# A change to a kernel

A Trainium2 kernel in raw Bass. Each change is traced through the code before it is run; then its result is given, and at the end why.

## The inputs

The reference program's inputs, by name, type and shape:

~~~text
x: float32 [4096, 128]
adj: float32 [4096, 4096]
L0_gnn_W: float32 [128, 128]
L0_gnn_B: float32 [128]
L1_gnn_gat_W: float32 [3, 128, 128]
L1_gnn_gat_a: float32 [3, 256, 1]
L1_gnn_edge_Wih: float32 [384, 128]
L1_gnn_edge_Whh: float32 [384, 128]
L1_gnn_edge_bih: float32 [384]
L1_gnn_edge_bhh: float32 [384]
L1_gnn_node_Wih: float32 [384, 128]
L1_gnn_node_Whh: float32 [384, 128]
L1_gnn_node_bih: float32 [384]
L1_gnn_node_bhh: float32 [384]
~~~

## The kernel

This version passes the check below. Parts that the changes do not touch are left out, as marked.

~~~python
from contextlib import ExitStack
import concourse.bass as bass
from concourse import mybir
F32 = mybir.dt.float32
BF16 = mybir.dt.bfloat16
FP8 = mybir.dt.float8e4
U32 = mybir.dt.uint32
I32 = mybir.dt.int32
U8 = mybir.dt.uint8
ALU = mybir.AluOpType
ACT = mybir.ActivationFunctionType
AX = mybir.AxisListType.X
P = 128
N = 4096
NT = N // P
SEG = 4
SEGW = N // SEG
CAND = 8 * SEG
SLOTS = 16
CHUNKS = 5
# ... lines 21 to 23 left out
RKEY, RROW, RSLOT, RVAL = 0, 1, 2, 3
REC = 4
RECS = REC * CHUNKS + 1
HEADS = 3
ROW = P + 3
# ... lines 29 to 31 left out
class Chain:
# ... lines 33 to 42 left out
    def link(self, ins):
        self.mark(ins)
        self.wait()
# ... lines 46 to 73 left out
def build(nc, d, out):
    x_d, adj_d = d["x"], d["adj"]
    table_d = nc.dram_tensor("node_table", (N, ROW), F32).ap()
    logit_d = nc.dram_tensor("logit_rows", (2 * HEADS, N), F32).ap()
    root = ExitStack()
    with root:
        def sb(name, shape, dt, ctx=root):
            return ctx.enter_context(nc.sbuf_tensor(name, shape, dt))
        def ps(name, shape, dt, ctx=root):
            return ctx.enter_context(nc.psum_tensor(name, shape, dt))
# ... lines 84 to 95 left out
        m["before"] = sb("before", [P, P], F32)
# ... lines 97 to 105 left out
        m["maskT"] = sb("maskT", [P, NT, N], U8)
# ... lines 107 to 114 left out
        with ExitStack() as ctx:
            w = first_norm(nc, root, ctx, sb, ps, sem, m, d, table_d)
        unfit = nc.values_load(m["flag"][0:1, 0:1], min_val=0, max_val=1)
        with nc.If(unfit != 0):
            with ExitStack() as ctx:
                logits_dense(nc, ctx, sb, ps, sem, m, w, adj_d, logit_d)
            with ExitStack() as ctx:
                attention_dense(nc, ctx, sb, ps, sem, m, w, adj_d, table_d, logit_d, out)
        with nc.Else():
            with ExitStack() as ctx:
                logits(nc, ctx, sb, ps, sem, m, w, table_d)
            with ExitStack() as ctx:
                attention(nc, ctx, sb, ps, sem, m, w, table_d, out)
def constants(nc, ctx, sb, sem, m):
# ... lines 129 to 136 left out
    def _(pool):
        pool.iota(oi[:, :], pattern=[[0, 1]], base=0, channel_multiplier=1)
        pool.iota(ii[:, :], pattern=[[1, EDGES]], base=0, channel_multiplier=0)
        pool.iota(ei[:, :], pattern=[[P, CHUNKS]], base=1, channel_multiplier=1)
        pool.iota(si[:, :].rearrange("p (g e) -> p g e", e=8), pattern=[[SEGW, SEG], [0, 8]], base=1,
                  channel_multiplier=0).then_inc(s_iota, 1)
# ... lines 143 to 148 left out
        for t, op, fill in (("ident", ALU.not_equal, 1.0), ("identb", ALU.not_equal, 1.0),
                            ("offdiag", ALU.not_equal, 0.0)):
            pool.affine_select(out=m[t][:, :], in_=m[t][:, :], compare_op=op, fill=fill, base=0,
                               pattern=[[-1, P]], channel_multiplier=1)
        pool.affine_select(out=m["before"][:, :], in_=m["before"][:, :], compare_op=ALU.is_gt, fill=0.0,
                           base=0, pattern=[[1, P]], channel_multiplier=-1)
    @block.vector
    def _(dve):
# ... lines 157 to 162 left out
        dve.tensor_scalar(m["halves"][:, :], m["iota"][:, 0:SLOTS], 0.5, None, ALU.mult)
def extract(nc, ctx, sb, ps, sem, m, x_d, adj_d):
    A = sb("A", [P, 2, N], F32, ctx)
    sg = sb("sg", [P, 2, SEGW], BF16, ctx)
    G = sb("G", [P, 2, CHUNKS, P], F32, ctx)
    S = sb("S", [P, 2, CHUNKS + 1, P], F32, ctx)
# ... lines 169 to 239 left out
    def _(pool):
        def clear(t, b, h):
# ... lines 242 to 246 left out
            pool.tensor_tensor(dtmp[:, b, :], blk, m["ident"][:, :], ALU.mult)
            pool.tensor_tensor(blk, blk, m["offdiag"][:, :], ALU.mult).then_inc(s_off, 1)
        def step(t, b, h):
            if not early(t, 2):
# ... lines 251 to 254 left out
                pool.tensor_scalar(S[:, b, CHUNKS, :], m["ident"][:, :], wt[:, b, CHUNKS:CHUNKS + 1], None, ALU.mult)
                for c in range(CHUNKS):
                    at = RROW * CHUNKS + c
                    last = pool.tensor_scalar(S[:, b, c, :], m["iota"][:, 0:P], rec[:, b, at:at + 1],
                                              wt[:, b, c:c + 1], ALU.is_equal, ALU.mult)
# ... lines 260 to 280 left out
    def _(dve):
        ch = Chain(dve, s_v)
        def step(t, b, h):
# ... lines 284 to 286 left out
            top, key, rank = (pay[:, b, at:at + CAND] for at in (VAL, KEY, RANK))
# ... lines 288 to 298 left out
            if weighed:
# ... lines 300 to 303 left out
                dve.scalar_tensor_tensor(wt[:, b, :], z[:, b, :], 1.0, e[:, b, :], ALU.is_lt, ALU.mult)\
# ... lines 305 to 323 left out
            if scanned:
                ch.link(dve.tensor_scalar(there[:, :], top, 0.0, None, ALU.is_gt))
# ... lines 326 to 329 left out
            if packed:
                ch.wait()
                ch.link(dve.tensor_tensor(kv[:, :, :, :], ed[:, :, KEY:KEY + 2 * CAND].rearrange(
                    "p c (g q) -> p c g q", g=2), spread(eo[:, :, :], 2, [P, CHUNKS, 2, CAND]), ALU.mult))
# ... lines 334 to 339 left out
            if packed:
                dve.tensor_scalar(idx[:, a, :], recs[:, RKEY, :], -1.0, 0.0, ALU.add, ALU.max).then_inc(s_idx, 1)
                ch.mark(dve.tensor_scalar(z[:, a, :], values, 0.0, 2.0, ALU.is_equal, ALU.mult))
                dve.tensor_copy(m["rec_all"][:, t - 1, :], rec[:, a, :])
            if scanned:
                dve.tensor_tensor(rank, posf[:, :], there[:, :], ALU.mult)
# ... lines 346 to 349 left out
            if scanned:
# ... lines 351 to 354 left out
                dve.tensor_scalar(less[:, :], psB[:, 0:1], -1.0, 0.5, ALU.mult, ALU.add)
                ch.mark(dve.tensor_scalar(half[:, :], cnt[:, :], 0.5, None, ALU.mult))
# ... lines 357 to 360 left out
            if scanned:
                dve.scalar_tensor_tensor(middle[:, :], half[:, :], -1.0, less[:, :], ALU.mult, ALU.add)\
# ... lines 363 to 374 left out
            if packed:
                dve.tensor_tensor(q[:, a, :], q[:, a, :], q[:, a, :], ALU.mult).then_inc(s_q, 1)
            if scanned:
# ... lines 378 to 381 left out
                dve.tensor_tensor(key, posf[:, :], there[:, :], ALU.mult).then_inc(s_pay, 1)
        ch.link(dve.memset(zero[:, :], 0.0))
        dve.tensor_copy(pay[:, 0, OWN:OWN + 1], m["own"][:, :])
        ch.link(dve.tensor_copy(pay[:, 1, OWN:OWN + 1], m["own"][:, :]))
# ... lines 386 to 389 left out
        ch.link(dve.tensor_reduce(sgs[:, :], m["signs"][:, :, :], AX, ALU.add))
        dve.tensor_tensor(bad[:, 0, :], sgs[:, :], m["cnt"][:, :], ALU.not_equal)
        dve.tensor_scalar(bad[:, 1, :], m["cnt"][:, :], float(SLOTS), None, ALU.is_gt)
        dve.tensor_scalar(bad[:, 2, :], m["ends"][:, :], float(EDGES), None, ALU.is_gt)
        ch.link(dve.tensor_scalar(bad[:, 3, :], m["full"][:, :], 0.0, None, ALU.is_gt))
# ... lines 395 to 399 left out
    def _(act):
        def signs(t, b, h):
            act.wait_ge(s_off, t + 1)
            act.sem_inc(s_ga, 1)
            act.activation(dsum[:, :], dtmp[:, b, :], ACT.Copy, accum_out=rec[:, b, RECS - 1:RECS])\
# ... lines 405 to 413 left out
        def keep(t, g):
# ... lines 415 to 418 left out
            act.activation(m["maskT"][:, 8 * g:8 * g + 8, bass.ds(t * P, P)],
                           psT[:, g % 2, :].rearrange("p (j i) -> p j i", i=P), ACT.Copy,
# ... lines 421 to 425 left out
        def keep_sum(t, b):
            act.wait_ge(s_sum, t + 1)
            act.sem_inc(s_ga, 1)
            act.activation(m["wsum"][:, bass.ds(t, 1)], psY[:, b, P:P + 1], ACT.Copy)
            act.activation(m["yT"][:, t, :], psY[:, b, 0:P], ACT.Copy).then_inc(s_y, 1)
# ... lines 431 to 493 left out
def first_norm(nc, root, ctx, sb, ps, sem, m, d, table_d):
# ... lines 495 to 518 left out
    parts = sb("bias_parts", [8, 3, P], BF16, ctx)
# ... lines 520 to 570 left out
    def _(sp):
# ... lines 572 to 579 left out
        def store(g, b, h):
            sp.wait_ge(s_h, g + 1)
            sp.sem_inc(s_gs, 1)
            sp.dma_start(rows_of(table_d, g), hb[:, b, :, :]).then_inc(s_tab[b], 16)
# ... lines 584 to 587 left out
    def _(pool):
# ... lines 589 to 602 left out
        pool.dma_start(bias_d.rearrange("j (q c) -> q j c", c=P), parts[:, :, :]).then_inc(s_bd, 16)
# ... lines 604 to 607 left out
    def _(act):
        def fetch(g, b, h):
# ... lines 610 to 612 left out
            act.activation(yb[:, b, :, :], m["yT"][:, bass.ds(g * FOUR, FOUR), :], ACT.Copy).then_inc(s_yb, 1)
        all_groups(act, fetch)
        def copy(g, b, h):
# ... lines 616 to 619 left out
            act.activation(hT[:, b, :, :], psM[:, b, :, :], ACT.Copy).then_inc(s_htc, 1)
# ... lines 621 to 661 left out
        def step(g, b, h):
            turn(g, b)
            if not early(g, 1):
                values(g - 1, 1 - b)
        all_groups(pe, step)
        values(NG - 1, 1)
    @block.vector
    def _(dve):
        ch = Chain(dve, s_ch)
        dve.memset(bi[:, :], 0.0)
        dve.memset(bh[:, :], 0.0).then_inc(s_zero, 1)
        dve.memset(w["ones3"][:, :], 1.0)
        dve.wait_ge(s_w0, 32)
        def biased(g, b, h):
            dve.wait_ge(s_x[b], 16 * (h + 1))
            dve.sem_inc(s_gv, 1)
            for j in range(FOUR):
                row = H[:, g * FOUR + j, :]
                last = dve.scalar_tensor_tensor(row, B0[:, :], m["wsum"][:, bass.ds(g * FOUR + j, 1)], row,
                                                ALU.mult, ALU.add)
            last.then_inc(s_xb, 1)
        def rows(g, b, h, last_one=False):
            ch.restart()
            dve.wait_ge(s_xb, g + 1)
            dve.wait_ge(s_mm, g + 1)
            dve.sem_inc(s_gv, 1)
            four = H[:, bass.ds(g * FOUR, FOUR), :]
            ch.mark(dve.tensor_tensor(four, psM[:, b, :, :], four, ALU.add))
            if not last_one:
                biased(g + 1, 1 - b, h + b)
            ch.wait()
            dve.sem_inc(s_pre, 1)
            for j in range(FOUR):
                last = dve.bn_stats(st[:, j, :], w["H"][:, g * FOUR + j, :])
            ch.link(last)
            for j in range(FOUR):
                last = dve.bn_aggr(mv[:, j, :], st[:, j, :])
            ch.link(last)
            dve.tensor_copy(w["mv"][:, bass.ds(g * FOUR, FOUR), :], mv[:, :, :])
            dve.tensor_scalar(w["rstd"][:, bass.ds(g * FOUR, FOUR)], mv[:, :, 1], EPS, None, ALU.add)\
                .then_inc(s_var, 1)
        biased(0, 0, 0)
        rows(0, 0, 0)
        rows(1, 1, 0)
        with dve.Fori(1, NG // 2 - 1) as i:
            rows(2 * i, 0, i)
            rows(2 * i + 1, 1, i)
        rows(NG - 2, 0, NG // 2 - 1)
        rows(NG - 1, 1, NG // 2 - 1, last_one=True)
        dve.wait_ge(s_t, 1)
        dve.tensor_copy(a6T[:, :], pa)
        dve.tensor_copy(gwT[:, :, :], pg[:, 0:3 * P].rearrange("p (k c) -> p k c", k=HEADS)).then_inc(s_c, 1)
        bias = Chain(dve, s_bc)
        dve.wait_ge(s_bl, 16 * len(bias_loads))
        bias.link(dve.tensor_tensor(bi[:, :], bi[:, :], bh[:, :], ALU.add))
        for j in range(3):
            bias.link(dve.tensor_copy(parts[:, j, :], bi[:, :]))
            if j < 2:
                bias.link(dve.tensor_tensor(bi[:, :], bi[:, :], parts[:, j, :], ALU.subtract))
        dve.sem_inc(s_b, 1)
        dve.wait_ge(s_o, 1)
        dve.tensor_copy(WA[:, :].rearrange("p (g k) -> p k g", g=2),
                        pwa.rearrange("p (k g) -> p k g", g=2)).then_inc(s_wac, 1)
        dve.wait_ge(s_sd, NG)
        def normalise(g, b, h):
            if not early(g, 2):
                dve.wait_ge(s_tab[b], 16 * h)
                dve.wait_ge(s_ht, g - 1)
                dve.sem_inc(s_gv, 1)
            for j in range(FOUR):
                t = g * FOUR + j
                last = dve.tensor_scalar(hb[:, b, j, :], w["H"][:, t, :], w["mv"][:, t, 0:1],
                                         w["rstd"][:, bass.ds(t, 1)], ALU.subtract, ALU.mult)
            last.then_inc(s_h, 1)
        all_groups(dve, normalise)
        for i, (_, key, j) in enumerate(names):
            dve.tensor_copy(w[key][:, j, :], pw[:, i, 0:3 * P])
        dve.wait_ge(s_v, NG)
        dve.tensor_copy(w["V"][:, :, :], psV)
    return w
# ... lines 742 to 769 stand in the diff
            ch.link(dve.tensor_copy(part, rest[:, :, :]))
# ... lines 771 to 806 stand in the diff
        n = 4
        for x in shape:
            n *= x
        ap = region[:, at[0]:at[0] + n].bitcast(dt)
        at[0] += n
        assert at[0] <= region.shape[1]
        if len(shape) == 2:
            return ap.rearrange("p (a b) -> p a b", b=shape[1])
        if len(shape) == 3:
            return ap.rearrange("p (a b c) -> p a b c", b=shape[1], c=shape[2])
        if len(shape) == 4:
            return ap.rearrange("p (a b c e) -> p a b c e", b=shape[1], c=shape[2], e=shape[3])
        return ap
    return place
class Gru:
    def __init__(self, tag, ctx, place, ps, sem, m, w, hb, supT, s_h, s_supc):
        self.m, self.w, self.hb, self.supT = m, w, hb, supT
        self.s_h, self.s_supc = s_h, s_supc
        self.s_gv, self.s_gp, self.s_ga, self.s_gt, self.s_gs = m["gates"]
        bufs = 2 if tag == "" else 1
        self.hT = place(bufs, P)
        self.nsT = place(bufs, P)
        self.g1 = place(bufs, 2, 2 * P)
        self.nn = place(bufs, 2, P)
        self.nt = place(bufs, 2, P)
        self.df = place(2, P)
        self.oo = place(P)
        self.st = place(6)
        self.mv = place(bufs, 2)
        self.root = place(bufs, 1)
        bank = ps("psHN" + tag, [P, 2, P], F32, ctx)
        self.psH, self.psN = bank[:, 0, :], bank[:, 1, :]
        self.psG = ps("psG" + tag, [P, bufs, 2, 4 * P], F32, ctx)
        self.s_ht = sem("s_ht3" + tag, ctx)
        self.s_htc = sem("s_htc3" + tag, ctx)
        self.s_ns = sem("s_ns" + tag, ctx)
        self.s_nsc = sem("s_nsc" + tag, ctx)
        self.s_gru = sem("s_gru" + tag, ctx)
        self.s_g1 = sem("s_g1" + tag, ctx)
        self.s_nn = sem("s_nn" + tag, ctx)
        self.s_nt = sem("s_nt" + tag, ctx)
        self.s_res = sem("s_res" + tag, ctx)
        self.s_var = sem("s_var3" + tag, ctx)
        self.s_root = sem("s_root" + tag, ctx)
        self.s_out = sem("s_rows" + tag, ctx)
    def turn_h(self, pe, t, b, landed):
        pe.wait_ge(self.s_h[b], landed)
        if not (isinstance(t, int) and t < 1):
            pe.wait_ge(self.s_nsc, t)
        pe.sem_inc(self.s_gt, 1)
        pe.transpose(self.psH, self.hb[:, b, :], self.m["ident"][:, :]).then_inc(self.s_ht, 1)
    def copy_h(self, act, t, b):
        act.wait_ge(self.s_ht, t + 1)
        act.sem_inc(self.s_ga, 1)
        act.activation(self.hT[:, b, :], self.psH, ACT.Copy).then_inc(self.s_htc, 1)
    def support(self, pe, t, b):
        pe.wait_ge(self.s_supc, t + 1)
        pe.wait_ge(self.s_htc, t + 1)
        pe.sem_inc(self.s_gt, 1)
        for k in range(HEADS):
            last = pe.matmul(self.psN, self.w["gatW"][:, k, :], self.supT[:, b, k + 1, :],
                             start=(k == 0), stop=(k == HEADS - 1))
        last.then_inc(self.s_ns, 1)
    def copy_support(self, act, t, b):
        act.wait_ge(self.s_ns, t + 1)
        act.sem_inc(self.s_ga, 1)
        act.activation(self.nsT[:, b, :], self.psN, ACT.Copy, scale=1.0 / HEADS).then_inc(self.s_nsc, 1)
    def from_h(self, pe, t, b, read=None):
        w, psG = self.w, self.psG[:, b]
        if read is not None:
            pe.wait_ge(self.s_nn, read)
        pe.wait_ge(self.s_htc, t + 1)
        pe.sem_inc(self.s_gt, 1)
        for j in range(2):
            pe.matmul(psG[:, j, :], w["ones3"][:, :], w["bias3"][:, j, :], start=True, stop=False)
            pe.matmul(psG[:, j, 0:2 * P], self.hT[:, b, :], w["hh"][:, j, 0:2 * P], start=False, stop=False)
            pe.matmul(psG[:, j, 3 * P:4 * P], self.hT[:, b, :], w["hh"][:, j, 2 * P:3 * P],
                      start=False, stop=False)
    def from_supports(self, pe, t, b):
        pe.wait_ge(self.s_nsc, t + 1)
# ... lines 887 to 899 left out
    def n_input(self, dve, ch, t, b, part):
        nn, psG = self.nn[:, b], self.psG[:, b]
        if part == 0:
            dve.wait_ge(self.s_g1, t + 1)
            dve.sem_inc(self.s_gv, 1)
            ch.mark(dve.scalar_tensor_tensor(nn[:, :, :], self.g1[:, b, :, 0:P], 1.0, psG[:, :, 3 * P:4 * P],
                                             ALU.add, ALU.mult))
        elif part == 1:
            ch.wait()
            dve.scalar_tensor_tensor(nn[:, :, :], nn[:, :, :], 0.5, psG[:, :, 2 * P:3 * P],
                                     ALU.mult, ALU.add).then_inc(self.s_nn, 1)
    def blend(self, dve, ch, t, b, landed, part):
# ... lines 912 to 920 left out
        if part == 1:
            ch.mark(dve.scalar_tensor_tensor(df[:, :, :], g1[:, :, P:2 * P], 1.0, df[:, :, :], ALU.add, ALU.mult))
        elif part == 2:
            ch.mark(dve.scalar_tensor_tensor(df[:, :, :], df[:, :, :], 0.5, nt[:, :, :], ALU.mult, ALU.add))
        elif part == 3:
            ch.mark(dve.tensor_tensor(oo[:, :], df[:, 0, :], df[:, 1, :], ALU.add))
        elif part == 4:
            ch.mark(dve.scalar_tensor_tensor(w["H"][:, t, :], oo[:, :], m["rec_all"][:, t, RECS - 1:RECS],
                                             hb[:, b, :], ALU.mult, ALU.add))
# ... lines 930 to 941 left out
    def normalise(self, dve, t, b):
        dve.wait_ge(self.s_root, t + 1)
        dve.sem_inc(self.s_gv, 1)
        dve.tensor_scalar(self.w["H"][:, t, :], self.w["H"][:, t, :], self.mv[:, b, 0:1], self.root[:, b, :],
                          ALU.subtract, ALU.mult).then_inc(self.s_out, 1)
def attention(nc, ctx, sb, ps, sem, m, w, table_d, out):
    place = carve(m["maskT"][:, :, :].rearrange("p a b -> p (a b)"))
# ... lines 949 to 953 left out
    S = place(2, C, K4 * P)
# ... lines 955 to 971 left out
    psL = ps("psL3", [P, HEADS * SLOTS], F32, ctx)
# ... lines 973 to 977 left out
    (s_rec, s_hot, s_eo, s_l, s_lgt, s_p, s_pn, s_pe, s_coef, s_sup, s_supc,
# ... lines 979 to 984 left out
    def _(sp):
        def store(g):
            sp.wait_ge(gru.s_out, 4 * g + 4)
# ... lines 988 to 990 left out
        def step(t, q, h):
            if not over(t, NT):
# ... lines 993 to 995 left out
                sp.dma_start(hb[:, q % 2, :], table_d[bass.ds(t * P, P), 0:P]).then_inc(s_h[q % 2], 16)
# ... lines 997 to 1002 left out
    def _(pool):
        def gather(t, q, h):
# ... lines 1005 to 1015 left out
            for c in range(C):
                pool.indirect_dma_start(G[:, q, c, :], None, table_d[:, :],
# ... lines 1018 to 1025 left out
    def _(dve):
        ch = Chain(dve, s_ch)
        def list_edges(t, q):
# ... lines 1029 to 1031 left out
            ch.link(dve.tensor_copy(recs[:, q, :], m["rec_all"][:, t, :]))
            dve.tensor_scalar(idx[:, q, :], rec[:, q, RKEY, :], -1.0, 0.0, ALU.add, ALU.max).then_inc(s_rec, 1)
        def list_rows(t, q, b, part):
            if part == 0:
                dve.tensor_copy(rows[:, b, 1:2], m["ends"][:, bass.ds(t, 1)])
                ch.mark(dve.tensor_scalar(rows[:, b, 2:3], m["cnt"][:, bass.ds(t, 1)], 0.5, None, ALU.mult))
# ... lines 1038 to 1045 left out
            elif part == 2:
                ch.mark(dve.tensor_scalar(nb[:, b, :], nb[:, b, :], -1.0, BIG, ALU.add, ALU.mult))
# ... lines 1048 to 1051 left out
        def edge_logits(t, q, h, b, k):
            if k == 0:
                dve.wait_ge(s_gath[q], 16 * C * (h + 1))
                if not early(t, 1):
                    dve.wait_ge(s_l, t)
                dve.sem_inc(s_gv, 1)
            last = dve.tensor_tensor(EO[:, :, k * SLOTS:(k + 1) * SLOTS], slot[:, b, :, :],
                                     G[:, q, :, P + k:P + k + 1].broadcast_to([P, C, SLOTS]), ALU.mult)
            if k == HEADS - 1:
                last.then_inc(s_eo, 1)
        def row_max(t, b, part):
            shape = [P, HEADS, SLOTS]
            if part == 0:
                dve.wait_ge(s_l, t + 1)
                dve.sem_inc(s_gv, 1)
                ch.mark(dve.tensor_tensor(L[:, b, :, :], psL[:, :].rearrange("p (k s) -> p k s", s=SLOTS),
# ... lines 1068 to 1075 left out
        def row_sum(t, b, part):
# ... lines 1077 to 1084 left out
            elif part == 2:
                dve.tensor_tensor(E[:, b, :, :], E[:, b, :, :], spread(den[:, :], 2, [P, HEADS, SLOTS]), ALU.mult)\
                    .then_inc(s_pn, 1)
        def coefficients(t, q, b, part):
            if part == 0:
# ... lines 1090 to 1096 left out
                for k in range(HEADS):
                    last = dve.tensor_tensor(PS[:, :, k * SLOTS:(k + 1) * SLOTS],
                                             pp[:, :, k * SLOTS:(k + 1) * SLOTS], slot[:, b, :, :], ALU.mult)
# ... lines 1100 to 1105 left out
            elif part == 2:
                ch.mark(dve.tensor_tensor(coef[:, b, :, :], pe3[:, :, :],
                                          spread(rec[:, q, RVAL, :], 2, [P, C, HEADS]), ALU.mult))
            elif part == 3:
                dve.sem_inc(s_cf, 1)
                for c in range(C):
                    last = dve.tensor_tensor(S[:, b, c, P:HEADS * P].rearrange("p (k i) -> p k i", i=P),
                                             spread(R[:, q, c, :], 1, [P, HEADS - 1, P]),
                                             spread(coef[:, b, c, 0:HEADS - 1], 2, [P, HEADS - 1, P]), ALU.mult)
# ... lines 1115 to 1168 left out
    def _(act):
        def node_sum(t, q, b):
# ... lines 1171 to 1174 left out
            for c in range(C):
                act.activation(S[:, b, c, 0:P], R[:, q, c, :], ACT.Copy, scale=rec[:, q, RVAL, c:c + 1])
        def last_head(t, q, b):
            act.wait_ge(s_cf, t + 1)
            act.sem_inc(s_ga, 1)
            for c in range(C):
                last = act.activation(S[:, b, c, HEADS * P:K4 * P], R[:, q, c, :], ACT.Copy,
# ... lines 1182 to 1187 left out
        def step(t, q, h):
# ... lines 1189 to 1199 left out
            if not (early(t, 1) or over(t, NT + 1)):
                act.wait_ge(s_sup, t)
                act.sem_inc(s_ga, 1)
                act.activation(supT[:, 1 - b, :, :].rearrange("p k i -> p (k i)"), psS[:, :], ACT.Copy)\
# ... lines 1204 to 1213 left out
    def _(pe):
        def step(t, q, h):
# ... lines 1216 to 1218 left out
            if not over(t, NT):
# ... lines 1220 to 1222 left out
                for c in range(C):
                    last = pe.matmul(psL[:, :], R[:, q, c, :], EO[:, c, :],
                                     start=(c == 0), stop=(c == C - 1))
                last.then_inc(s_l, 1)
# ... lines 1227 to 1253 left out
class DenseSum:
# ... lines 1255 to 1260 left out
    def turn(self, pe, src, n, multiply):
        for c in range(NT // 4):
            for j in range(4):
                at = (4 * c + j) * P
                last = pe.transpose(self.psT[:, j, :], src[:, at:at + P], self.m["ident"][:, :])
# ... lines 1266 to 1271 left out
    def copy(self, act, n):
        for c in range(NT // 4):
            act.wait_ge(self.s_turned, n * (NT // 4) + c + 1)
            act.sem_inc(self.s_ga, 1)
            act.activation(self.T[:, :, :], self.psT[:, :, :], ACT.Copy).then_inc(self.s_copied, 1)
def weights_dense(nc, ctx, sb, ps, sem, m, x_d, adj_d):
    place = carve(m["maskT"][:, :, :].rearrange("p a b -> p (a b)"))
    A, B, X = place(N), place(N), place(NT, P)
    s_x, s_a, s_q, s_e, s_wt, s_sum, s_y, s_ch = (
# ... lines 1281 to 1297 left out
    def _(dve):
        ch = Chain(dve, s_ch)
        def weigh(t):
# ... lines 1301 to 1303 left out
            ch.link(dve.tensor_scalar(B[:, :], A[:, :], 0.0, 2.0, ALU.is_equal, ALU.mult))
            ch.link(dve.tensor_tensor(A[:, :], A[:, :], B[:, :], ALU.add))
            ch.link(dve.reciprocal(B[:, :], A[:, :]))
            ch.link(dve.tensor_scalar(B[:, :], B[:, :], -1.0, None, ALU.add))
            dve.tensor_tensor(B[:, :], B[:, :], B[:, :], ALU.mult).then_inc(s_q, 1)
            dve.wait_ge(s_e, t + 1)
            dve.sem_inc(s_gv, 1)
            ch.link(dve.scalar_tensor_tensor(A[:, :], A[:, :], 1.0, B[:, :], ALU.is_lt, ALU.mult))
            ch.link(dve.tensor_reduce(m["wsum"][:, bass.ds(t, 1)], A[:, :], AX, ALU.add))
# ... lines 1313 to 1315 left out
    def _(act):
        def step(t):
            act.wait_ge(s_q, t + 1)
            act.sem_inc(s_ga, 1)
            act.activation(B[:, :], B[:, :], ACT.Exp, scale=-2.0).then_inc(s_e, 1)
# ... lines 1321 to 1323 left out
            act.activation(m["yT"][:, t, :], psY[:, 0:P], ACT.Copy).then_inc(s_y, 1)
# ... lines 1325 to 1336 left out
def logits_dense(nc, ctx, sb, ps, sem, m, w, adj_d, logit_d):
    place = carve(m["maskT"][:, :, :].rearrange("p a b -> p (a b)"))
    A, Mp, Mm = place(N), place(N), place(N)
    K2 = 2 * HEADS
    up, e6, l6 = place(2, K2), place(K2), place(K2)
    rows = place(N)
    s_a, s_m, s_u, s_e6, s_t, s_tc, s_out, s_ch = (
# ... lines 1344 to 1346 left out
    psU = ps("psU_d", [P, 2, 512], F32, ctx)
# ... lines 1348 to 1350 left out
    def _(sp):
# ... lines 1352 to 1358 left out
        sp.dma_start(logit_d, rows[0:K2, :]).then_inc(s_out, 16)
        sp.wait_ge(s_out, 16)
    @block.vector
    def _(dve):
        ch = Chain(dve, s_ch)
        def step(t):
# ... lines 1365 to 1368 left out
            ch.link(dve.tensor_tensor(blk, blk, m["offdiag"][:, :], ALU.mult))
            dve.tensor_scalar(Mp[:, :], A[:, :], 0.0, None, ALU.is_gt)
            dve.tensor_scalar(Mm[:, :], A[:, :], 0.0, None, ALU.is_lt).then_inc(s_m, 1)
            dve.wait_ge(s_u, t + 1)
            dve.sem_inc(s_gv, 1)
            ch.link(dve.tensor_copy(up[:, :, :], psU[:, :, 0:K2]))
            ch.link(dve.tensor_tensor(e6[:, 0:HEADS], up[:, 0, 0:HEADS], up[:, 1, HEADS:K2], ALU.add))
            ch.link(dve.tensor_tensor(e6[:, HEADS:K2], up[:, 1, 0:HEADS], up[:, 0, HEADS:K2], ALU.add))
            dve.scalar_tensor_tensor(l6[:, :], e6[:, :], 0.2, e6[:, :], ALU.mult, ALU.max).then_inc(s_e6, 1)
        tile_by_tile(dve, step)
    @block.scalar
    def _(act):
        def step(t):
# ... lines 1382 to 1385 left out
            act.activation(rows[0:K2, bass.ds(t * P, P)], psR[0:K2, 0:P], ACT.Copy).then_inc(s_tc, 1)
        tile_by_tile(act, step)
    @block.tensor
    def _(pe):
        def step(t):
            pe.wait_ge(s_m, t + 1)
            pe.sem_inc(s_gt, 1)
            for n, mask in ((0, Mp), (1, Mm)):
                last = ds.turn(pe, mask, 2 * t + n, lambda j, block_t, first, last, n=n: pe.matmul(
                    psU[:, n, 0:K2], block_t, w["V"][:, j, :], start=first, stop=last))
            last.then_inc(s_u, 1)
# ... lines 1397 to 1402 left out
def attention_dense(nc, ctx, sb, ps, sem, m, w, adj_d, table_d, logit_d, out):
    place = carve(m["maskT"][:, :, :].rearrange("p a b -> p (a b)"))
    K4 = HEADS + 1
    A, Mp, L, Ep, Em = (place(N) for _ in range(5))
    Mm = place(N)
# ... lines 1408 to 1413 left out
    s_all, s_h0, s_a, s_el, s_m, s_lk, s_lg, s_ex, s_s, s_sum, s_supc, s_stored, s_ch = (
        sem(n + "_ad", ctx) for n in ("all", "h0", "a", "el", "m", "lk", "lg", "ex", "s", "sum", "supc", "st", "ch"))
# ... lines 1416 to 1420 left out
    def _(sp):
        sp.dma_start(hall[:, :, :], table_d.rearrange("(t p) c -> p t c", p=P)[:, :, 0:P]).then_inc(s_all, 16)
        def load(t):
# ... lines 1424 to 1427 left out
            sp.dma_start(hb[:, 0, :], table_d[bass.ds(t * P, P), 0:P]).then_inc(s_h0, 16)
# ... lines 1429 to 1435 left out
        sp.wait_ge(gru.s_out, NT)
# ... lines 1437 to 1442 left out
    def _(dve):
        ch = Chain(dve, s_ch)
        def step(t):
# ... lines 1446 to 1449 left out
            ch.link(dve.tensor_tensor(blk, blk, m["offdiag"][:, :], ALU.mult))
            dve.tensor_scalar(Mp[:, :], A[:, :], 0.0, None, ALU.is_gt)
            ch.link(dve.tensor_scalar(Mm[:, :], A[:, :], 0.0, None, ALU.is_lt))
            dve.sem_inc(s_m, 1)
            for k in range(HEADS):
# ... lines 1455 to 1458 left out
                ch.link(dve.memset(L[:, :], -BIG))
                ch.link(dve.copy_predicated(L[:, :], Mp[:, :].bitcast(I32), Ep[:, :]))
                ch.link(dve.copy_predicated(L[:, :], Mm[:, :].bitcast(I32), Em[:, :]))
                dve.sem_inc(s_lk, 1)
                ch.link(dve.tensor_reduce(mx[:, :], L[:, :], AX, ALU.max))
                ch.link(dve.tensor_scalar(L[:, :], L[:, :], mx[:, :], None, ALU.subtract))
# ... lines 1465 to 1467 left out
                ch.link(dve.reciprocal(den[:, :], den[:, :]))
                ch.link(dve.scalar_tensor_tensor(L[:, :], L[:, :], den[:, :], A[:, :], ALU.mult, ALU.mult))
# ... lines 1470 to 1477 left out
    def _(act):
        def step(t):
# ... lines 1480 to 1488 left out
            act.activation(supT[:, 0, :, :], psS[:, :, :], ACT.Copy).then_inc(s_supc, 1)
# ... lines 1490 to 1513 left out
def kernel(**inputs):
# ... lines 1515 to 1523 left out
    out = nc.dram_tensor("out", (N, P), F32, kind="ExternalOutput").ap()
# ... lines 1525 to 1527 left out
~~~

## The check

Each version is built for the chip and then run in the instruction-level simulator with its race detector on. The run must end, and the outputs must be finite and agree with the reference within bounds. A version can fail by a data race, a semaphore race, a deadlock, NaN or inf, wrong values, a read of memory that it has not written, or a refusal by the build. The simulator fills memory that was never written with NaN and refuses most reads of bytes that still belong to an earlier tile.

## Change 1, to the kernel above

~~~diff
--- before.py
+++ after.py
@@ -742,28 +742,34 @@
 def logits(nc, ctx, sb, ps, sem, m, w, table_d):
     M9 = 3 * HEADS
     W = 512
+    GROUPS, WIDE = 4, 32
+    ROUNDS = N // (GROUPS * W)
+    TPR = NT // ROUNDS
+    SUB = W // P
     rest = sb("rest", [P, NT, HEADS], F32, ctx)
-    parts = sb("parts", [P, NT, M9], BF16, ctx)
-    U = sb("U", [M9, N], F32, ctx)
-    comb = sb("comb", [M9, HEADS], F32, ctx)
-    lg = sb("lg", [P, NT, HEADS], F32, ctx)
+    parts = sb("parts", [P, NT, WIDE], BF16, ctx)
+    U = sb("U", [P, ROUNDS, W], F32, ctx)
+    comb = sb("comb", [P, GROUPS, HEADS], F32, ctx)
+    lg = sb("lg", [P, ROUNDS, TPR, HEADS], F32, ctx)
     lk = sb("lk", [P, NT, HEADS], F32, ctx)
-    psU = ps("psU", [P, 2, W], F32, ctx)
-    psL = ps("psL", [P, NT, HEADS], F32, ctx)
+    psU = ps("psU", [P, ROUNDS, W], F32, ctx)
+    psL = ps("psL", [P, ROUNDS, SUB, GROUPS, HEADS], F32, ctx)
     s_comb, s_c3 = sem("s_comb", ctx), sem("s_ch3", ctx)
     s_parts, s_u, s_uc, s_l, s_e, s_out = (sem(n, ctx) for n in
                                            ("s_parts", "s_u", "s_uc", "s_l", "s_e", "s_logit"))
     block = ctx.enter_context(nc.Block())
     @block.gpsimd
     def _(pool):
-        pool.memset(comb[:, :], 0.0).then_inc(s_comb, 1)
+        pool.memset(comb[:, :, :], 0.0).then_inc(s_comb, 1)
         for j in range(3):
             pool.wait_ge(s_comb, j + 1)
-            pool.affine_select(out=comb[:, :], in_=comb[:, :], compare_op=ALU.not_equal, fill=1.0,
-                               base=-HEADS * j, pattern=[[-1, HEADS]], channel_multiplier=1).then_inc(s_comb, 1)
+            pool.affine_select(out=comb[:, :, :], in_=comb[:, :, :], compare_op=ALU.not_equal, fill=1.0,
+                               base=-HEADS * j, pattern=[[-WIDE, GROUPS], [-1, HEADS]],
+                               channel_multiplier=1).then_inc(s_comb, 1)
     @block.vector
     def _(dve):
         ch = Chain(dve, s_c3)
+        dve.memset(parts[:, :, M9:WIDE], 0.0)
         ch.link(dve.tensor_copy(rest[:, :, :], w["V"][:, :, 0:HEADS]))
         for j in range(3):
             part = parts[:, :, j * HEADS:(j + 1) * HEADS]
@@ -771,36 +777,46 @@
             if j < 2:
                 ch.link(dve.tensor_tensor(rest[:, :, :], rest[:, :, :], part, ALU.subtract))
         dve.sem_inc(s_parts, 1)
-        dve.wait_ge(s_l, 1)
-        ch.link(dve.tensor_copy(lg[:, :, :], psL[:, :, :]))
-        dve.scalar_tensor_tensor(lk[:, :, :], lg[:, :, :], 0.2, lg[:, :, :], ALU.mult, ALU.max).then_inc(s_e, 1)
+        for r in range(ROUNDS):
+            dve.wait_ge(s_l, r + 1)
+            ch.link(dve.tensor_copy(lg[:, r, :, :].rearrange("p (q s) k -> p s q k", s=SUB), psL[:, r, :, :, :]))
+            dve.scalar_tensor_tensor(lk[:, r * TPR:(r + 1) * TPR, :], lg[:, r, :, :], 0.2, lg[:, r, :, :],
+                                     ALU.mult, ALU.max).then_inc(s_e, 1)
     @block.tensor
     def _(pe):
+        def combine(r):
+            pe.wait_ge(s_uc, r + 1)
+            for s in range(SUB):
+                last = pe.matmul(psL[:, r, s, :, :].rearrange("p q k -> p (q k)"), U[:, r, s * P:(s + 1) * P],
+                                 comb[:, :, :].rearrange("p q k -> p (q k)"), start=True, stop=True)
+            last.then_inc(s_l, 1)
         pe.wait_ge(s_parts, 1)
-        for c in range(N // W):
-            if c >= 2:
-                pe.wait_ge(s_uc, c - 1)
+        pe.wait_ge(s_comb, 4)
+        for r in range(ROUNDS):
             for j in range(NT):
-                last = pe.matmul(psU[0:M9, c % 2, :], parts[:, j, :],
-                                 m["maskT"][:, j, c * W:(c + 1) * W].bitcast(FP8),
-                                 start=(j == 0), stop=(j == NT - 1))
+                for q in range(GROUPS):
+                    at = (r * GROUPS + q) * W
+                    last = pe.matmul(psU[q * WIDE:(q + 1) * WIDE, r, :], parts[:, j, :],
+                                     m["maskT"][:, j, at:at + W].bitcast(FP8),
+                                     start=(j == 0), stop=(j == NT - 1))
+                if r and j == 3:
+                    combine(r - 1)
             last.then_inc(s_u, 1)
-        pe.wait_ge(s_comb, 4)
-        pe.wait_ge(s_uc, N // W)
-        for t in range(NT):
-            last = pe.matmul(psL[:, t, :], U[:, t * P:(t + 1) * P], comb[:, :], start=True, stop=True)
-        last.then_inc(s_l, 1)
+        combine(ROUNDS - 1)
     @block.scalar
     def _(act):
-        for c in range(N // W):
-            act.wait_ge(s_u, c + 1)
-            act.activation(U[:, c * W:(c + 1) * W], psU[0:M9, c % 2, :], ACT.Copy).then_inc(s_uc, 1)
+        for r in range(ROUNDS):
+            act.wait_ge(s_u, r + 1)
+            act.activation(U[:, r, :], psU[:, r, :], ACT.Copy).then_inc(s_uc, 1)
     @block.sync
     def _(sp):
-        sp.wait_ge(s_e, 1)
-        sp.dma_start(table_d.rearrange("(t p) c -> p t c", p=P)[:, :, P:P + HEADS], lk[:, :, :],
-                     allow_slow_non_contiguous=True).then_inc(s_out, 16)
-        sp.wait_ge(s_out, 16)
+        table = table_d.rearrange("(t p) c -> p t c", p=P)
+        for r in range(ROUNDS):
+            sp.wait_ge(s_e, r + 1)
+            tiles = slice(r * TPR, (r + 1) * TPR)
+            sp.dma_start(table[:, tiles, P:P + HEADS], lk[:, tiles, :],
+                         allow_slow_non_contiguous=True).then_inc(s_out, 16)
+        sp.wait_ge(s_out, 16 * ROUNDS)
 def carve(region):
     at = [0]
     def place(*shape, dt=F32):
~~~

### Trace

1. The hunks in order.
   - Constants: with N=4096 and W=512, GROUPS=4, WIDE=32, ROUNDS=2, TPR=16, SUB=4, M9=9.
   - Buffers: `parts` widens to [P,32,32] BF16, `U` becomes [P,2,512], `comb` [P,4,3], `lg` [P,2,16,3]. `psU` stays [P,2,512] and `psL` becomes [P,2,4,4,3].
   - Pool: memset and `affine_select` over the 3-D `comb`.
   - DVE: a memset of `parts[:, :, 9:32]`, then a two-round drain of `psL` into `lg` and `lk`.
   - PE: four column groups per `j`, and `combine(r)`; `s_comb` is waited for earlier, and the `s_uc` wait with `c - 1` is gone.
   - ACT: two copies of 128 partitions each.
   - SP: two stores into `table_d`, and a final wait for 32.

2. Space. `parts` goes from 32\*9\*2 = 576 to 2048 bytes per partition. `U` falls from 16384 to 4096 bytes, and `comb` goes from 12 to 48. The SBUF total shrinks. `psU` remains 4096 bytes, which is two banks, and `psL` remains 96 floats, or 384 bytes. PSUM use is unchanged.

3. Does `comb` select the right rows? The affine value is p - 3j - 32q - k, and 1.0 is filled where it is zero, so comb[32q+3j+k, q, k] = 1. For q=3, j=2, k=2 that is partition 104, inside 128. Pool increments `s_comb` to 1 after the memset and to 2, 3 and 4 after the selects. Each select waits for the previous completion (1, 2, 3), and PE waits for 4. All 12 columns are initialised on all 128 partitions.

4. Who writes the padding of `parts`? `dve.memset(parts[:, :, M9:WIDE], 0.0)` carries no increment. The following `ch.link(dve.tensor_copy(rest...))` and five further linked instructions sit behind it on the same engine. The Trainium skill's PSUM page calls the VectorE queue strict FIFO, and its VectorE page has the next op not start until the pipe empties, while warning that this is no visibility fence for an immediate reader. Here the reader is PE, behind several semaphore-waited DVE instructions and then `dve.sem_inc(s_parts, 1)`. The three data slices cover columns 0:9 and the memset covers 9:32, so 32 columns are written with no overlap.

5. The column-group matmuls. For r=0, j=0 the outputs are `psU[0:32,0,:]`, `[32:64]`, `[64:96]` and `[96:128]`. The stationary operand is [128,32], the moving operand [128,512], and one output fills one 2 KiB bank on one quadrant. The moving columns for r=0, q=3 are 1536:2048, and for r=1, q=3 they are 3584:4096, ending exactly at N. Does the start of group q=1 erase group q=0's partial sums? All four share the bank, but the Trainium skill's PSUM page limits the clear to the bank and the quadrants written, and calls groups in different quadrants independent. Its TensorE page allows an output start at 0/32/64/96 as the column tile. Row tile 0 is used by all of them, so the different-row-tile collision does not arise. The operand dtypes are the old ones.

6. Handoff PE to ACT. `last` after the j loop is j=31, q=3; the `last` inside `combine` is local to it. `s_u` reaches 1 and then 2. MATMULs complete in program order, so the last one covers all four quadrants. ACT reads `psU[:, 0, :]` at s_u≥1 while PE writes bank r=1. No bank is reused in two rounds, so the removed `s_uc` wait guarded a reuse that no longer exists. All 128 partitions of each bank are written before ACT reads them, with zeros on rows 32q+9..32q+31.

7. `combine(0)` runs in round 1 after j=3. It waits for s_uc≥1, which needs ACT's first copy, which needs s_u≥1, already issued by PE. There is no cycle. Its starts clear bits in the `psL` bank, not in the open `psU` bank, since `psU` fills two whole banks. `combine(1)` waits for s_uc≥2 after s_u=2; this closes too. Stationary `U[:, r, s*128:(s+1)*128]` is fp32 [128,128] and moving `comb` is fp32 [128,12], giving an output of 12 contiguous floats. Each is a single start-and-stop matmul, so clearing the bits of the neighbouring outputs harms no sum.

8. Index mapping. The column of `U` is node (4r+q)\*512 + 128s + m, which is tile 16r + 4q + s. `lg[:, r, :, :].rearrange("p (q s) k -> p s q k", s=4)` puts psL[r,s,q,k] at local tile 4q+s. For r=1, s=2, q=3 that is local 14, tile 30, and the node is 7\*512+256 = 3840 = 30\*128. It agrees. Three free dimensions on each side match in shape [4,4,3].

9. DVE drain. r=0 waits for s_l≥1, r=1 for s_l≥2. Each copy is linked before the `scalar_tensor_tensor` that reads `lg`. The `lk` slices 0:16 and 16:32 are disjoint, and `s_e` reaches 1 and 2.

10. Is the read of `psL[:, 0]` ordered against `combine(1)` in the same bank? The bytes are disjoint: floats 0..47 against 48..95. `combine(1)` waits only for `s_uc`, and no DVE increment reaches PE, so no semaphore orders the pair within the bank. In time, DVE is released at the end of `combine(0)` and copies 48 elements per partition. PE still has 28\*4 = 112 matmuls of 512 columns, and ACT must then copy a full bank before `combine(1)` may start. At roughly 213 ns each by the TensorE rate, that is over 20 µs against well under 1 µs. An actual simultaneous access does not arise unless DVE is delayed, and its queue holds nothing else. A detector demanding a semaphore for each bank would still object. `turn_h` waits for `s_nsc` before writing `psH` beside `psN`, which suggests bank sharing is normally guarded, though there the accesses lie close in time.

11. SP. The stores wait for s_e≥1 and s_e≥2, write disjoint tiles 0:16 and 16:32 of columns 128:131, and share `s_out`. The only wait is for the sum 32, so partial counts from two DMAs in flight cannot release it early.

12. Weighing. Values, initialisation, semaphore counts and space all close. The riskiest new access is the DVE read of `psL[:, 0]` beside PE's later `psL[:, 1]` writes. The bytes are disjoint, and `pe.wait_ge(s_uc, r + 1)` after 112 matmuls keeps the two far apart in time, without formally ordering them. The forecast is a pass, with a bank-level race as the chief alternative.

Verdict before the run: it passes the check (chance of passing: 72 in 100).

### Result

The version failed with a data race.

~~~text
PsumBankConflict: PSUM bank conflict (core 0): PE WRITE(psL) and the earlier DVE READ(psL) both use PSUM bank 2, partitions 0-31, and nothing orders them: the earlier instruction is DVE instruction #1312 and engine PE is only synchronized with DVE instructions through #1311.
Prior Instruction I-5298 : DVE TensorCopy wait:S[s_l]>=1 out=[dt.float32@lg_set:[[96, 128], [3, 4], [12, 4], [1, 3]]] in=[dt.float32@psL_set:[[96, 128], [1, 48]]]  update:S[s_ch3]++1
Current Instruction I-5571 :  PE Matmult wait:S[s_uc]>=2 out=[dt.float32@psL_set+48:[[96, 128], [1, 12]]] in=[dt.float32@comb_set:[[12, 128], [1, 12]], dt.float32@U_set+512:[[1024, 128], [1, 128]]] start_tensor_calc=True stop_tensor_calc=True tile_size=(128, 128) tile_position=(0, 0) 
~~~

## Trying a fix

Step 10 found this: DVE #1312, the copy waiting for s_l>=1, reads psL_set, while the PE matmul waiting for s_uc>=2 writes psL_set+48 in bank 2, with PE synchronized only through #1311. combine(1) must wait for that copy; s_e>=1 supplies this without more PSUM.

~~~diff
--- before.py
+++ after.py
@@ -786,4 +786,6 @@
     def _(pe):
         def combine(r):
+            if r:
+                pe.wait_ge(s_e, r)
             pe.wait_ge(s_uc, r + 1)
             for s in range(SUB):
~~~

The first s_e increment comes from the scalar_tensor_tensor that follows the linked copy of psL round 0, so s_e>=1 orders the copy before combine(1). No cycle forms: that increment needs only combine(0). The second increment follows combine(1) through s_l>=2, so PE's wait cannot miscount it. Space is unchanged. The remaining risk is a fault in the second drain or the second store, which the stopped run had not reached. Chance of passing: 88 in 100.

The patched version passed the check.

The run confirms that one wait through DVE's first drain is enough for the check; the patched version was not run on a chip. It cures the fault and keeps both rounds and the column groups. `combine(1)` now also waits for the first `scalar_tensor_tensor`, which touches no PSUM. Giving each round's `psL` its own bank should mend it at the allocation instead, without that wait.

## Why change 1 failed

The rule comes from the message and agrees with the Trainium skill's PSUM page: two engines are kept apart by bank and quadrant, not by address. In the passing kernel a single `last.then_inc(s_l, 1)` followed all writes of `psL`, so PE wrote nothing there after DVE's read began.

Whether a chip would be harmed is unclear and not run. The PSUM page has an error only when accesses coincide; 112 matmuls and a copy normally separate these two, but no semaphore guarantees it.

The trace in hindsight. Step 10 wrote that "no semaphore orders the pair within the bank", then excused the pair by time, and step 12 forecast a pass. Step 10 did note that a detector demanding a semaphore for each bank would object; the false step was to rank that below the elapsed matmuls, which are no order for a race detector. The check names a race detector, and the cited PSUM page asks for a semaphore guard by bank and quadrant. The `s_nsc` wait in `turn_h`, which step 10 quoted, pointed the same way.

Its time estimate was also too firm. The 112 matmuls are 28 sets of four in different column groups, and the TensorE page lets such tiles run concurrently, so about 213 ns each in sequence may overstate the gap. "No DVE increment reaches PE" is too broad as well: `s_parts` does, but before the copy. The trace named no second fault, and the run of the patched version showed none.

To carry over. When one drain of a PSUM tensor at the end becomes a drain per round, look for a wait on the writing engine that passes through the previous round's read whenever the rounds share a bank in the same 32-partition quadrant. Disjoint columns and a long stretch of intervening matmuls are not such a wait.
